# A change to a kernel

A Trainium2 kernel in raw Bass. Each change is traced through the code before it is run; then its result is given, and at the end why.

## The inputs

From the reference program:

~~~python
kernel_name = 'mk_seq_postln_d2_jaxref_r8_37ae21'
~~~

The reference program's inputs, by name, type and shape:

~~~text
L0_attn_x: float32 [4, 1024, 128]
L0_attn_t: float32 [512, 128]
L0_ffn_w_shared_in: float32 [128, 256]
L0_ffn_w_shared_out: float32 [128, 128]
L0_ffn_w1_shared: float32 [128, 256]
L0_ffn_w2: float32 [8, 128, 128]
L0_ffn_w_gate: float32 [128, 8]
L0_ffn_gate_bias: float32 [8]
L1_attn_phazor: float32 [128, 2]
L1_attn_phazor_init: float32 [128, 2]
L1_attn_last_conv_re: float32 [128]
L1_attn_last_conv_im: float32 [128]
L1_ffn_w_shared_in: float32 [128, 256]
L1_ffn_w_shared_out: float32 [128, 128]
L1_ffn_w1_shared: float32 [128, 256]
L1_ffn_w2: float32 [8, 128, 128]
L1_ffn_w_gate: float32 [128, 8]
L1_ffn_gate_bias: float32 [8]
~~~

## The kernel

This version passes the check below. Parts that the changes do not touch are left out, as marked.

~~~python
import numpy as np
import concourse.bass as bass
from concourse import mybir
from contextlib import ExitStack
F32 = mybir.dt.float32
ALU = mybir.AluOpType
ACT = mybir.ActivationFunctionType
AX = mybir.AxisListType
ADD, SUB, MUL = ALU.add, ALU.subtract, ALU.mult
P = 128
BATCH, TIME = 4, 1024
TAPS = 512
CHUNKS = TIME // P
WIDE = BATCH * P
HALF = WIDE // 2
GROUP = 512
TILES = GROUP // P
EXPERTS = 8
HALF_EXPERTS = EXPERTS // 2
EPS = 1e-5
FFT = 1536
BLOCKS = 6
ORDER = [1, 5, 3, 2, 4, 0]
ROOT = float(np.sqrt(3.0) / 2)
ROOT_P = float(1.0 / np.sqrt(P))
GROUPS = 2 * BATCH
UNITS = 2 * GROUPS
ROUTES = 2 * BATCH
NT = 2 * TILES
LOGITS = NT * EXPERTS
DOUBLINGS = 10
SMALL_TABLES = 3
def forward_matrices():
    m = np.zeros((BLOCKS, 4, P, P))
    n2, k2 = np.arange(P)[:, None], np.arange(P)[None, :]
    q_scale = {1: -1, 2: -ROOT, 3: -1, 4: -ROOT, 5: -1}
    for k1 in range(1, 6):
        angle = -2 * np.pi * (k1 + 12 * k2) * n2 / FFT
        c, s, q = np.cos(angle), np.sin(angle), q_scale[k1]
        m[k1] = c, -q * s, s, q * c
    j = np.arange(64)[None, :]
    at0, at6 = -2 * np.pi * 12 * j * n2 / FFT, -2 * np.pi * (6 + 12 * j) * n2 / FFT
    m[0, 0, :, :64], m[0, 2, :, :64] = np.cos(at0), np.sin(at0)
    m[0, 1, :, 64:], m[0, 3, :, 64:] = np.cos(at6), np.sin(at6)
    m[0, 2, :, 0] = np.cos(np.pi * n2[:, 0])
# ... lines 46 to 61 left out
def constants():
    bin0 = np.zeros((P, 2), np.float32)
    bin0[0, 0] = 1.0
    bin0[1:, 1] = 1.0
    return {
        "fwd": np.ascontiguousarray(forward_matrices().transpose(2, 0, 1, 3)),
        "inv": np.ascontiguousarray(inverse_matrices().transpose(2, 0, 1, 3)),
        "ident": np.eye(P, dtype=np.float32),
        "centre": (np.eye(P) - 1.0 / P).astype(np.float32),
        "bin0": bin0,
        "rank": np.tile(np.arange(EXPERTS, 0, -1, dtype=np.float32), (P, NT, 1)),
    }
FWD = ["d06", "E", "d24", "D", "s15", "d15", "A", "B", "H", "F", "re1", "re5", "C", "G", "V1", "V5",
       "re3", "V3", "Em", "Ep", "Fm", "Fp", "V2", "V4", "re2", "re4", "k0", "k6"]
T_DVE = ["delta", "re3", "V3", "A", "re1", "re5", "C", "V1", "V5", "Em", "Ep", "Fm", "Fp", "re2", "re4",
         "k0", "k6"]
INV = ["a", "rm", "cc", "sm", "aR", "t2", "r", "g", "v", "uu", "p", "m", "gv", "s", "um",
       "e", "o", "ep", "t1", "q", "y3", "y0", "y6", "f", "qr", "qm", "w", "y1", "y5", "y7", "y2", "y4"]
U_READY = {1: "V1", 5: "V5", 3: "V3", 2: "re2", 4: "re4", 0: "k6"}
GATE_STEPS = 17
def after(steps, name):
    return steps.index(name) + 1
TURNS = [(kind, half, i) for half in range(2) for kind in "fi" for i in range(BLOCKS)]
ROUTE_SLOT = {1: 2, 3: 3, 5: 4, 7: 5, 9: 6, 11: 7}
TURN_SLOT = {1: (4, 5), 2: (6, 7)}
def channel_turns():
    order = [(1, 0), (1, 1), (1, 2), (1, 3)]
    for n in range(UNITS):
        if 0 <= n - 2 < GROUPS:
            order.append((2, n - 2))
        if 0 <= n - 4 < GROUPS:
            order.append((3, n - 4))
        for k in TURN_SLOT.get(n, ()):
            order.append((1, k))
    return order
CH_TURN = {key: i for i, key in enumerate(channel_turns())}
def build(nc, d, out):
    ctx = ExitStack()
    with ctx:
        def sb(name, shape, dt=F32):
            return ctx.enter_context(nc.sbuf_tensor(name, shape, dt))
        def sem(name):
            return ctx.enter_context(nc.semaphore(name))
        xy = sb("xy", [P, CHUNKS, WIDE])
        y_all = xy[:].rearrange("p n (b c) -> p n b c", b=BATCH)
        out_tok = xy[:].rearrange("p n c -> p (n c)")[:, 0:4 * GROUP].rearrange("p (i t c) -> p i t c", i=4, t=TILES)
# ... lines 108 to 110 left out
        def blocks(ap, n, size):
            return [ap[:, i * size:(i + 1) * size] for i in range(n)]
# ... lines 113 to 126 left out
        h_shared = blocks(first[:, 9216:10240], 2, GROUP)
# ... lines 128 to 133 left out
        ySB = blocks(second[:, 11264:12288], 2, GROUP)
        hs = blocks(third[:, 0:3072], 6, GROUP) + blocks(third[:, 6144:8192], 4, GROUP) + blocks(third[:, 3072:6144], 6, GROUP)
        bin0 = sb("bin0", [P, 2])
        ident = sb("ident", [P, P])
# ... lines 138 to 140 left out
        w_rin = [sb(f"w_rin{l}", [P, 2 * P]) for l in range(2)]
        w_out = [sb(f"w_out{l}", [P, 1 + EXPERTS, P]) for l in range(2)]
        w_gate = [sb(f"w_gate{l}", [P, EXPERTS]) for l in range(2)]
        bias = [sb(f"bias{l}", [P, EXPERTS]) for l in range(2)]
        w_mean = [sb(f"w_mean{l}", [P, 1 + EXPERTS]) for l in range(2)]
        xT = [sb(f"xT{k}", [P, GROUP]) for k in range(GROUPS)]
        tok1 = [sb(f"tok1_{i}", [P, GROUP]) for i in range(2)]
        shifted, expo, key, pick = (sb(n, [P, NT, EXPERTS]) for n in ("shifted", "expo", "key", "pick"))
        gate = sb("gate", [P, 2, EXPERTS, TILES])
        gateT = [sb(f"gateT{i}", [2 * EXPERTS * TILES, P]) for i in range(2)]
        peak, total, rtotal, top, peak2, top2 = (sb(n, [P, NT]) for n in ("peak", "total", "rtotal", "top", "peak2", "top2"))
        junk = sb("junk", [P, 1 + EXPERTS, P])
        ssq, ve, rs = ([sb(f"{n}{i}", [P, TILES]) for i in range(2)] for n in ("ssq", "ve", "rs"))
        ssq3, ve3, rs3 = ([sb(f"{n}{i}", [P, TILES]) for i in range(2)] for n in ("ssq3_", "ve3_", "rs3_"))
        stats1, sums1 = sb("stats1", [P, BATCH * NT, 6]), sb("sums1", [P, BATCH * NT, 2])
        nm1, dm1, qm1, vr1, ve1, rs1, sh1 = (sb(n, [P, BATCH, NT])
                                             for n in ("nm1_", "dm1_", "qm1_", "vr1_", "ve1_", "rs1_", "sh1_"))
        eps = sb("eps", [P, NT])
        half_neg, half_pos = sb("half_neg", [P, NT]), sb("half_pos", [P, 1])
        euler = sb("euler", [P, 1])
        phazor, phazor_init, last = sb("phazor", [P, 2]), sb("phazor_init", [P, 2]), sb("last", [P, 2])
        col = sb("col", [P, 16])
        powers = sb("powers", [P, DOUBLINGS, 4])
        small_tmp = sb("small_tmp", [P, 16])
        cosT, sinT, in_re, in_im = (sb(n, [P, TIME]) for n in ("cosT", "sinT", "in_re", "in_im"))
        ps = [ctx.enter_context(nc.psum_tensor(f"ps{i}", [P, GROUP], F32)) for i in range(8)]
        turn_ps = [ps[turn % 3 + 3 * half] for half in range(2) for turn in range(12)]
        t_ps = [ps[4], ps[5]]
        gate_ps, shared_ps, y_ps, to_tok, to_tok3, to_ch, route_ps = ps[0], ps[1], ps[3], ps[4], ps[5], ps[6], ps[7]
        routed_ps, h_first = ps[2], xT[GROUPS - 1]
        r_logit, r_key, r_rank, r_rest = (route_ps[:, i * LOGITS:(i + 1) * LOGITS].rearrange("p (a e) -> p a e", a=NT)
                                          for i in range(4))
        r_gateT = route_ps[0:2 * EXPERTS * TILES, 256:256 + P]
        gates = nc.dram_tensor("gates", (ROUTES, 2 * EXPERTS * TILES, P), F32).ap()
        x_loaded = [[sem(f"x_loaded{h}_{n}") for n in range(CHUNKS)] for h in range(2)]
        t_loaded, param_loaded = sem("t_loaded"), sem("param_loaded")
        fwd_loaded = [sem(f"fwd_loaded{i}") for i in range(3)]
        inv_loaded, const_loaded = sem("inv_loaded"), sem("const_loaded")
        weights_loaded = [sem(f"weights_loaded{l}") for l in range(2)]
        set_up, rank_set = sem("set_up"), sem("rank_set")
        dve_tab = sem("dve_tab")
        dve_t, fwd_step = sem("dve_t"), [sem(f"fwd_step{h}") for h in range(2)]
        t_block, x_block, t_kept, dve_t0 = sem("t_block"), sem("x_block"), sem("t_kept"), sem("dve_t0")
        products, spectra, z_block, z_kept = sem("products"), sem("spectra"), sem("z_block"), sem("z_kept")
        dve_inv = [sem(f"dve_inv{h}") for h in range(2)]
# ... lines 186 to 191 left out
        gate_written = [sem(f"gate_written{i}") for i in range(2)]
        spread_done = [[sem(f"spread_done{i}_{part}") for part in range(2)] for i in range(2)]
        gate_done, up_done, silu_done, h_done = (sem(n) for n in ("gate_done", "up_done", "silu_done", "h_done"))
        scaled, y_ready, summed, tok_ready = sem("scaled"), sem("y_ready"), sem("summed"), sem("tok_ready")
        squared, pool_ve, pool_rs, normed = sem("squared"), sem("pool_ve"), sem("pool_rs"), sem("normed")
        driven, scanned, turned, subbed = sem("driven"), sem("scanned"), sem("turned"), sem("subbed")
        z_ready, z_added = sem("z_ready"), sem("z_added")
        squared3, pool_ve3, pool_rs3, normed3 = sem("squared3"), sem("pool_ve3"), sem("pool_rs3"), sem("normed3")
        stored = [sem(f"stored{i}") for i in range(4)]
        x_dram = d["L0_attn_x"].rearrange("b (n p) c -> p n b c", p=P)
        out_dram = out.rearrange("b (g n p) c -> p b g n c", p=P, g=2)
        def x_turn(n):
            return CH_TURN[(1, n) if n < GROUPS else (3, n - GROUPS)] + 1
        LN1_STEPS = NT + 5
        SMALL_STEPS = 2 + 4 * (DOUBLINGS - 1) + 6 * SMALL_TABLES
        TABLE_STEPS = 2 * (DOUBLINGS - SMALL_TABLES) + 2
        block = ctx.enter_context(nc.Block())
        @block.sync
        def _(sp):
            sp.dma_start(t_in, d["L0_attn_t"].rearrange("(n p) c -> p n c", p=P)).then_inc(t_loaded, 16)
            for half in range(2):
                b = 2 * half
                for n in (0, 6, 2, 4, 1, 5, 3, 7):
                    sp.dma_start(y_all[:, n, b:b + 2], x_dram[:, n, b:b + 2]).then_inc(x_loaded[half][n], 16)
            sp.dma_start(inv, d["inv"]).then_inc(inv_loaded, 16)
            for l in range(2):
                name = f"L{l}_ffn_"
                sp.dma_start(w_sin[l][:], d[name + "w_shared_in"]).then_inc(weights_loaded[l], 16)
                sp.dma_start(w_rin[l][:], d[name + "w1_shared"]).then_inc(weights_loaded[l], 16)
                sp.dma_start(w_out[l][:, 0], d[name + "w_shared_out"]).then_inc(weights_loaded[l], 16)
                sp.dma_start(w_out[l][:, 1:], d[name + "w2"].rearrange("e h c -> h e c")).then_inc(weights_loaded[l], 16)
                sp.dma_start(w_gate[l][:], d[name + "w_gate"]).then_inc(weights_loaded[l], 16)
                sp.dma_start(bias[l][:], d[name + "gate_bias"].partition_broadcast(P)).then_inc(weights_loaded[l], 16)
            def write_gates(r):
                sp.wait_ge(gate_copied, r + 1)
                sp.dma_start(gates[r], gateT[r % 2][:]).then_inc(gate_written[r % 2], 16)
            def spread_part(n, r, g, part):
                first_row = (2 * g + part) * HALF_EXPERTS * TILES
                rows = gates[r, first_row:first_row + HALF_EXPERTS * TILES].rearrange("a c -> (a c)")
                target = wbc[n % 2][:, part * HALF_EXPERTS:(part + 1) * HALF_EXPERTS]
                sp.dma_start(target.rearrange("p e c -> p (e c)"), rows.partition_broadcast(P)).then_inc(
                    spread_done[n % 2][part], 16)
            def spread_gates(n):
                r, g = n // 2, n % 2
                if g == 0:
                    sp.wait_ge(gate_written[r % 2], 16 * (r // 2 + 1))
                if n >= 2:
                    sp.wait_ge(scaled, EXPERTS * (n - 2) + HALF_EXPERTS)
                spread_part(n, r, g, 0)
                if n >= 2:
                    sp.wait_ge(scaled, EXPERTS * (n - 1))
                spread_part(n, r, g, 1)
            def store(n):
                sp.wait_ge(normed, n + 1)
                b, g = (n - GROUPS) // 2, n % 2
                sp.dma_start(out_dram[:, b, g], out_tok[:, n % 4]).then_inc(stored[n % 4], 16)
            write_gates(0)
            spread_gates(0)
            spread_gates(1)
            write_gates(1)
            spread = 2
            for n in range(UNITS):
                if n - 1 in ROUTE_SLOT:
                    write_gates(ROUTE_SLOT[n - 1])
                written = 2 * sum(k < n for k in ROUTE_SLOT) + 4
                while spread < min(n + 4, written):
                    spread_gates(spread)
                    spread += 1
                if n - 1 >= GROUPS:
                    store(n - 1)
            store(UNITS - 1)
            for i in range(4):
                sp.wait_ge(stored[i], 16 * 2)
        @block.tensor
        def _(pe):
            mm = nc.tensor.matmul
            def filter_block(i):
                k = ORDER[i]
                if i >= 2:
                    pe.wait_ge(t_kept, 2 * (i - 1))
                for o in range(2):
                    for q in range(2):
                        last_ = mm(t_ps[i % 2][:, o * P:(o + 1) * P], fwd[:, k, 2 * o + q, :], t_u[:, k, q, :],
                                   start=(q == 0), stop=(q == 1))
                last_.then_inc(t_block, 1)
            def bank_free(turn):
                if turn % 12 < 3:
                    if turn >= 12:
                        pe.wait_ge(t_kept, 2 * (BLOCKS - 1))
                        pe.wait_ge(dve_t0, 4)
                    return
                kind, half, i = TURNS[turn - 3]
                if kind == "f":
                    pe.wait_ge(products, 2 * (6 * half + i + 1))
                else:
                    pe.wait_ge(z_kept, 2 * (6 * half + i + 1))
            def transform_block(turn):
# ... lines 289 to 297 left out
                for o in range(2):
                    for q in range(2):
                        last_ = mm(turn_ps[turn][:, o * HALF:(o + 1) * HALF], matrix[:, k, 2 * o + q, :], source[q],
                                   start=(q == 0), stop=(q == 1))
                last_.then_inc(done, 1)
            def channels(norm, k):
                turn = CH_TURN[(norm, k)]
                if norm == 1:
                    pe.wait_ge(normed1, k + 1)
                    rows = tok1[k % 2]
                elif norm == 2:
                    pe.wait_ge(normed, k + 1)
                    rows = x2tok[k % 6]
                else:
                    pe.wait_ge(normed3, k + 1)
                    rows = x3tok[k % 2]
                if turn:
                    pe.wait_ge(ch_copied, turn)
                for t in range(TILES):
                    last_ = nc.tensor.transpose(to_ch[:, t * P:(t + 1) * P], rows[:, t * P:(t + 1) * P], ident[:])
                last_.then_inc(ch_ready, 1)
            def tokens(n):
                pe.wait_ge(summed, n + 1)
                if n:
                    pe.wait_ge(normed, n)
                for t in range(TILES):
                    last_ = nc.tensor.transpose(to_tok[:, t * P:(t + 1) * P], ySB[n % 2][:, t * P:(t + 1) * P], ident[:])
                last_.then_inc(tok_ready, 1)
            def tokens3(m):
                pe.wait_ge(subbed, m + 1)
                if m:
                    pe.wait_ge(normed3, m)
                for t in range(TILES):
                    last_ = mm(to_tok3[:, t * P:(t + 1) * P], zT[m % 2][:, t * P:(t + 1) * P], centre[:],
                               start=True, stop=True)
                last_.then_inc(z_ready, 1)
            def logits(r):
                l = r // BATCH
                pe.wait_ge(ch_copied, x_turn(2 * r + 1))
                if r:
                    pe.wait_ge(gate_copied, r)
                for t in range(NT):
                    x = xT[2 * (r % BATCH) + t // TILES]
                    last_ = mm(route_ps[:, t * EXPERTS:(t + 1) * EXPERTS], x[:, (t % TILES) * P:(t % TILES + 1) * P],
                               w_gate[l][:], start=True, stop=True)
                last_.then_inc(logits_done, 1)
            def turn_gates(r):
                pe.wait_ge(dve_gate, (r + 1) * GATE_STEPS)
                nc.tensor.transpose(r_gateT, gate[:].rearrange("p g e t -> p (g e t)"), ident[:]).then_inc(gate_turned, 1)
            def hidden_shared(n):
                l, x = n // GROUPS, xT[n % GROUPS]
                pe.wait_ge(ch_copied, x_turn(n))
                if n == 0:
                    pe.wait_ge(z_kept, 12)
                else:
                    pe.wait_ge(silu_done, 2 * n)
                mm(gate_ps[:], w_sin[l][:, 0:P], x[:], start=True, stop=True).then_inc(gate_done, 1)
                if n:
                    pe.wait_ge(h_done, 2 * n - 1)
                mm(shared_ps[:], w_sin[l][:, P:2 * P], x[:], start=True, stop=True).then_inc(up_done, 1)
            def hidden_routed(n):
                l, x = n // GROUPS, xT[n % GROUPS]
                pe.wait_ge(silu_done, 2 * n + 1)
                mm(gate_ps[:], w_rin[l][:, 0:P], x[:], start=True, stop=True).then_inc(gate_done, 1)
                if n == 1:
                    pe.wait_ge(h_done, 2)
                if n >= 2:
                    pe.wait_ge(scaled, EXPERTS * n)
                mm(routed_ps[:], w_rin[l][:, P:2 * P], x[:], start=True, stop=True).then_inc(up_done, 1)
            def experts(n, between):
                l = n // GROUPS
                pe.wait_ge(centred, (l + 1) * (1 + EXPERTS))
                if n:
                    pe.wait_ge(summed, n)
                else:
                    pe.wait_ge(z_kept, 24)
                pe.wait_ge(h_done, 2 * n + 1)
                mm(y_ps[:], w_out[l][:, 0], h_shared[n % 2], start=True, stop=False)
                for e in range(EXPERTS):
                    pe.wait_ge(scaled, EXPERTS * n + e + 1)
                    last_ = mm(y_ps[:], w_out[l][:, 1 + e], hs[(EXPERTS * n + e) % 16], start=False,
                               stop=(e == EXPERTS - 1))
                    if e == EXPERTS - 1:
                        last_.then_inc(y_ready, 1)
                    if e in between:
                        between[e]()
            def slot(n):
                if 2 <= n + 1 < UNITS:
                    hidden_shared(n + 1)
                if 0 <= n - 2 < GROUPS:
                    channels(2, n - 2)
                if 2 <= n + 1 < UNITS:
                    hidden_routed(n + 1)
                if 0 <= n - 4 < GROUPS:
                    channels(3, n - 4)
                if n:
                    tokens(n - 1)
                between = {}
                if n - 1 in ROUTE_SLOT:
                    between[3] = lambda: turn_gates(ROUTE_SLOT[n - 1])
                if 0 <= n - 3 < GROUPS:
                    between[2] = lambda: tokens3(n - 3)
                if n in TURN_SLOT:
                    between[4] = lambda: channels(1, TURN_SLOT[n][0])
                    between[6] = lambda: channels(1, TURN_SLOT[n][1])
                if n in ROUTE_SLOT:
                    between[7] = lambda: logits(ROUTE_SLOT[n])
                experts(n, between)
            pe.wait_ge(dve_t, len(T_DVE))
            for i in range(4):
                pe.wait_ge(fwd_loaded[i // 2], 16)
                filter_block(i)
            transform_block(0)
            pe.wait_ge(fwd_loaded[2], 16)
            filter_block(4)
            transform_block(1)
            filter_block(5)
            for turn in range(2, 6):
                transform_block(turn)
            pe.wait_ge(inv_loaded, 16)
            for turn in range(6, 13):
                transform_block(turn)
            pe.wait_ge(const_loaded, 16 * 4)
# ... lines 421 to 431 left out
            channels(1, 2)
            transform_block(17)
            channels(1, 3)
            logits(1)
            transform_block(18)
            transform_block(19)
            hidden_shared(1)
            transform_block(20)
            turn_gates(1)
            hidden_routed(1)
            for turn in range(21, 24):
                transform_block(turn)
            pe.wait_ge(weights_loaded[1], 16 * 6)
            for n in range(UNITS):
                slot(n)
            tokens(UNITS - 1)
        @block.scalar
        def _(act):
            run = nc.scalar.activation
            act.dma_start(fwd[:, 1:6:4], d["fwd"][:, 1:6:4]).then_inc(fwd_loaded[0], 16)
            act.dma_start(fwd[:, 2:4], d["fwd"][:, 2:4]).then_inc(fwd_loaded[1], 16)
            act.dma_start(fwd[:, 0:5:4], d["fwd"][:, 0:5:4]).then_inc(fwd_loaded[2], 16)
            act.dma_start(bin0[:], d["bin0"]).then_inc(const_loaded, 16)
            act.dma_start(ident[:], d["ident"]).then_inc(const_loaded, 16)
            act.dma_start(centre[:], d["centre"]).then_inc(const_loaded, 16)
            act.dma_start(rank[:], d["rank"]).then_inc(const_loaded, 16)
            def keep_filter(i):
                k = ORDER[i]
                act.wait_ge(t_block, i + 1)
                run(t_spec[:, k, 0:2], t_ps[i % 2][:, 0:2 * P].rearrange("p (a c) -> p a c", a=2), ACT.Copy).then_inc(t_kept, 1)
                run(t_spec[:, k, 2], t_ps[i % 2][:, 0:P], ACT.Copy).then_inc(t_kept, 1)
            def keep_inverse(turn):
                _, half, i = TURNS[turn]
                act.wait_ge(z_block, 6 * half + i + 1)
                for o in range(2):
                    run(u[half][ORDER[i]][o], turn_ps[turn][:, o * HALF:(o + 1) * HALF], ACT.Copy).then_inc(z_kept, 1)
            def centre_weights(l):
                act.wait_ge(weights_loaded[l], 16 * 6)
                for e in range(1 + EXPERTS):
                    run(junk[:, e], w_out[l][:, e], ACT.Copy, scale=-1.0 / P, accum_out=w_mean[l][:, e:e + 1]).then_inc(mean_found, 1)
                for e in range(1 + EXPERTS):
                    act.wait_ge(mean_found, l * (1 + EXPERTS) + e + 1)
                    run(w_out[l][:, e], w_out[l][:, e], ACT.Identity, bias=w_mean[l][:, e:e + 1]).then_inc(centred, 1)
            def normalise1(k):
                b, g = k // 2, k % 2
                act.wait_ge(pool_ln1, (b + 1) * 3)
                if k >= 2:
                    act.wait_ge(ch_ready, CH_TURN[(1, k - 2)] + 1)
                for t in range(TILES):
                    chunk = g * TILES + t
                    last_ = run(tok1[k % 2][:, t * P:(t + 1) * P], y_all[:, chunk, b, :], ACT.Identity,
                                bias=sh1[:, b, chunk:chunk + 1], scale=rs1[:, b, chunk:chunk + 1])
                last_.then_inc(normed1, 1)
            def copy_channels(norm, k):
                turn = CH_TURN[(norm, k)]
                act.wait_ge(ch_ready, turn + 1)
                if norm == 2:
                    if k >= 4:
                        act.wait_ge(driven, 2 * (k - 3))
                    target = x2T[k % 4]
                else:
                    if norm == 1 and k == GROUPS - 1:
                        act.wait_ge(scaled, EXPERTS)
                    target = xT[k][:]
                run(target, to_ch[:], ACT.Copy).then_inc(ch_copied, 1)
            def silu(n, kind):
                act.wait_ge(gate_done, 2 * n + kind + 1)
                if n:
                    act.wait_ge(h_done, 2 * n + kind - 1)
                run(sil[kind], gate_ps[:], ACT.Silu).then_inc(silu_done, 1)
            def exponentials(r):
                act.wait_ge(dve_gate, r * GATE_STEPS + 3)
                run(expo[:], shifted[:], ACT.Exp).then_inc(exp_done, 1)
            def copy_gates(r):
                act.wait_ge(gate_turned, r + 1)
                if r >= 2:
                    act.wait_ge(gate_written[r % 2], 16 * (r // 2))
                run(gateT[r % 2][:], r_gateT, ACT.Copy).then_inc(gate_copied, 1)
            def token_rows(n):
                if n < GROUPS:
                    return x2tok[n % 6]
                return out_tok[:, n % 4].rearrange("p t c -> p (t c)")
            def squares(n):
                act.wait_ge(tok_ready, n + 1)
                if n >= 2:
                    act.wait_ge(pool_ve, n - 1)
                if 6 <= n < GROUPS:
                    act.wait_ge(z_added, n - 5)
                    act.wait_ge(ch_ready, CH_TURN[(2, n - 6)] + 1)
                if n - GROUPS >= 4:
                    act.wait_ge(stored[n % 4], 16)
                rows = token_rows(n)
                for t in range(TILES):
                    last_ = run(rows[:, t * P:(t + 1) * P], to_tok[:, t * P:(t + 1) * P], ACT.Square, scale=ROOT_P,
                                accum_out=ssq[n % 2][:, t:t + 1])
                last_.then_inc(squared, 1)
            def normalise(n):
                act.wait_ge(pool_rs, n + 1)
                rows = token_rows(n)
                for t in range(TILES):
                    last_ = run(rows[:, t * P:(t + 1) * P], to_tok[:, t * P:(t + 1) * P], ACT.Copy,
                                scale=rs[n % 2][:, t:t + 1])
                last_.then_inc(normed, 1)
            def squares3(m):
                act.wait_ge(z_added, m + 1)
                if m >= 2:
                    act.wait_ge(pool_ve3, m - 1)
                    act.wait_ge(ch_ready, CH_TURN[(3, m - 2)] + 1)
                for t in range(TILES):
                    last_ = run(x3tok[m % 2][:, t * P:(t + 1) * P], to_tok3[:, t * P:(t + 1) * P], ACT.Square,
                                scale=ROOT_P, accum_out=ssq3[m % 2][:, t:t + 1])
                last_.then_inc(squared3, 1)
            def normalise3(m):
                act.wait_ge(pool_rs3, m + 1)
                for t in range(TILES):
                    last_ = run(x3tok[m % 2][:, t * P:(t + 1) * P], to_tok3[:, t * P:(t + 1) * P], ACT.Copy,
                                scale=rs3[m % 2][:, t:t + 1])
                last_.then_inc(normed3, 1)
            def table_products(j):
                n, im = 1 << j, powers[:, j, 1:2]
                act.wait_ge(pool_tab, SMALL_STEPS)
                if j > SMALL_TABLES:
                    act.wait_ge(dve_tab, 2 * (j - SMALL_TABLES))
                run(cosT[:, n:2 * n], sinT[:, 0:n], ACT.Copy, scale=im).then_inc(act_tab, 1)
                run(sinT[:, n:2 * n], cosT[:, 0:n], ACT.Copy, scale=im).then_inc(act_tab, 1)
            def factor_products():
                act.wait_ge(dve_tab, TABLE_STEPS - 2)
                run(in_re[:], sinT[:], ACT.Copy, scale=phazor_init[:, 1:2]).then_inc(act_tab, 1)
                run(in_im[:], sinT[:], ACT.Copy, scale=phazor_init[:, 0:1]).then_inc(act_tab, 1)
            def slot(n):
                if 2 <= n + 1 < UNITS:
                    silu(n + 1, 0)
                if 0 <= n - 2 < GROUPS:
                    copy_channels(2, n - 2)
                if 2 <= n + 1 < UNITS:
                    silu(n + 1, 1)
                if n - 1 in ROUTE_SLOT:
                    exponentials(ROUTE_SLOT[n - 1])
                if 0 <= n - 4 < GROUPS:
                    copy_channels(3, n - 4)
                if n:
                    squares(n - 1)
                if n in TURN_SLOT:
                    normalise1(TURN_SLOT[n][0])
                if n:
                    normalise(n - 1)
                if n - 1 in ROUTE_SLOT:
                    copy_gates(ROUTE_SLOT[n - 1])
                if n in TURN_SLOT:
                    copy_channels(1, TURN_SLOT[n][0])
                    normalise1(TURN_SLOT[n][1])
                if 0 <= n - 3 < GROUPS:
                    squares3(n - 3)
                if n in TURN_SLOT:
                    copy_channels(1, TURN_SLOT[n][1])
                if 0 <= n - 3 < GROUPS:
                    normalise3(n - 3)
                if n == 1:
                    factor_products()
# ... lines 591 to 611 left out
            copy_channels(1, 3)
            exponentials(1)
            table_products(7)
            keep_inverse(18)
            keep_inverse(19)
            silu(1, 0)
            keep_inverse(20)
            copy_gates(1)
            silu(1, 1)
            for turn in range(21, 24):
                keep_inverse(turn)
            table_products(8)
            table_products(9)
            for n in range(UNITS):
                slot(n)
            squares(UNITS - 1)
            normalise(UNITS - 1)
        @block.gpsimd
        def _(pool):
            tt, ts_ = nc.gpsimd.tensor_tensor, nc.gpsimd.tensor_scalar
            pool.dma_start(phazor[:], d["L1_attn_phazor"]).then_inc(param_loaded, 16)
            pool.dma_start(phazor_init[:], d["L1_attn_phazor_init"]).then_inc(param_loaded, 16)
            pool.dma_start(last[:, 0:1], d["L1_attn_last_conv_re"].rearrange("(p o) -> p o", o=1)).then_inc(param_loaded, 16)
            pool.dma_start(last[:, 1:2], d["L1_attn_last_conv_im"].rearrange("(p o) -> p o", o=1)).then_inc(param_loaded, 16)
            nc.gpsimd.memset(half_neg[:], -0.5).then_inc(set_up, 1)
            nc.gpsimd.memset(eps[:], EPS).then_inc(set_up, 1)
            nc.gpsimd.memset(half_pos[:], 0.5).then_inc(set_up, 1)
            nc.gpsimd.memset(euler[:], float(np.e)).then_inc(set_up, 1)
            nc.gpsimd.memset(cosT[:, 0:1], 1.0).then_inc(pool_tab, 1)
            nc.gpsimd.memset(sinT[:, 0:1], 0.0).then_inc(pool_tab, 1)
            zr, zi = powers[:, :, 0], powers[:, :, 1]
            def decay():
# ... lines 644 to 648 left out
                pool.wait_ge(pool_col, 2)
                tt(col[:, 3:4], col[:, 2:3], half_pos[:, 0:1], ALU.pow).then_inc(pool_col, 1)
                tt(col[:, 4:5], col[:, 2:3], half_neg[:, 0:1], ALU.pow).then_inc(pool_col, 1)
                pool.wait_ge(pool_col, 4)
                ts_(powers[:, 0, 0:2], phazor[:], col[:, 4:5], None, MUL).then_inc(pool_col, 1)
                ts_(col[:, 5:6], col[:, 3:4], -1.0, None, MUL).then_inc(pool_col, 1)
                pool.wait_ge(pool_col, 6)
                tt(col[:, 6:7], euler[:, 0:1], col[:, 5:6], ALU.pow).then_inc(pool_col, 1)
                pool.wait_ge(pool_col, 7)
            def square_power(j):
                pool.wait_ge(pool_tab, 2 + 4 * j)
                re, im = zr[:, j:j + 1], zi[:, j:j + 1]
                tt(powers[:, j, 2:3], re, re, MUL).then_inc(pool_tab, 1)
                tt(powers[:, j, 3:4], im, im, MUL).then_inc(pool_tab, 1)
                ts_(powers[:, j + 1, 1:2], re, im, 2.0, MUL, MUL).then_inc(pool_tab, 1)
                pool.wait_ge(pool_tab, 2 + 4 * j + 3)
                tt(zr[:, j + 1:j + 2], powers[:, j, 2:3], powers[:, j, 3:4], SUB).then_inc(pool_tab, 1)
            def small_table(j):
                n, re, im = 1 << j, zr[:, j:j + 1], zi[:, j:j + 1]
                done = 2 + 4 * (DOUBLINGS - 1) + 6 * j
                pool.wait_ge(pool_tab, done)
                ts_(cosT[:, n:2 * n], cosT[:, 0:n], re, None, MUL).then_inc(pool_tab, 1)
                ts_(small_tmp[:, 0:n], sinT[:, 0:n], im, None, MUL).then_inc(pool_tab, 1)
                ts_(sinT[:, n:2 * n], cosT[:, 0:n], im, None, MUL).then_inc(pool_tab, 1)
                ts_(small_tmp[:, 8:8 + n], sinT[:, 0:n], re, None, MUL).then_inc(pool_tab, 1)
                pool.wait_ge(pool_tab, done + 4)
                tt(cosT[:, n:2 * n], cosT[:, n:2 * n], small_tmp[:, 0:n], SUB).then_inc(pool_tab, 1)
                tt(sinT[:, n:2 * n], sinT[:, n:2 * n], small_tmp[:, 8:8 + n], ADD).then_inc(pool_tab, 1)
            def first_state():
                re, im = zr[:, 0:1], zi[:, 0:1]
                tt(col[:, 8:9], last[:, 1:2], im, MUL).then_inc(pool_col, 1)
                tt(col[:, 9:10], last[:, 1:2], re, MUL).then_inc(pool_col, 1)
                tt(col[:, 12:13], last[:, 0:1], re, MUL).then_inc(pool_col, 1)
                tt(col[:, 13:14], last[:, 0:1], im, MUL).then_inc(pool_col, 1)
                pool.wait_ge(pool_col, 11)
                tt(col[:, 10:11], col[:, 12:13], col[:, 8:9], SUB).then_inc(pool_col, 1)
                tt(col[:, 11:12], col[:, 13:14], col[:, 9:10], ADD).then_inc(pool_col, 1)
            def product_sums(half, i):
                k, turn = ORDER[i], 6 * half + i
                pool.wait_ge(products, 2 * (turn + 1))
                p0, p1 = prod[turn % 2]
                tt(spec[half][k][0], p0[:, 0:HALF], p0[:, HALF:2 * HALF], SUB).then_inc(spectra, 1)
                tt(spec[half][k][1], p1[:, 0:HALF], p1[:, HALF:2 * HALF], ADD).then_inc(spectra, 1)
            def scale_shift1(b):
                pool.wait_ge(dve_ln1, (b + 1) * LN1_STEPS)
                tt(ve1[:, b], vr1[:, b], eps[:], ADD).then_inc(pool_ln1, 1)
                pool.wait_ge(pool_ln1, b * 3 + 1)
                tt(rs1[:, b], ve1[:, b], half_neg[:], ALU.pow).then_inc(pool_ln1, 1)
                pool.wait_ge(pool_ln1, b * 3 + 2)
                tt(sh1[:, b], nm1[:, b], rs1[:, b], MUL).then_inc(pool_ln1, 1)
            def root(n):
                pool.wait_ge(squared, n + 1)
                tt(ve[n % 2][:], ssq[n % 2][:], eps[:, 0:TILES], ADD).then_inc(pool_ve, 1)
                pool.wait_ge(pool_ve, n + 1)
                if n >= 2:
                    pool.wait_ge(normed, n - 1)
                tt(rs[n % 2][:], ve[n % 2][:], half_neg[:, 0:TILES], ALU.pow).then_inc(pool_rs, 1)
            def root3(m):
                pool.wait_ge(squared3, m + 1)
                tt(ve3[m % 2][:], ssq3[m % 2][:], eps[:, 0:TILES], ADD).then_inc(pool_ve3, 1)
                pool.wait_ge(pool_ve3, m + 1)
                if m >= 2:
                    pool.wait_ge(normed3, m - 1)
                tt(rs3[m % 2][:], ve3[m % 2][:], half_neg[:, 0:TILES], ALU.pow).then_inc(pool_rs3, 1)
            def drive_state(m):
                lo, hi = m % 2 * GROUP, (m % 2 + 1) * GROUP
                pool.wait_ge(ch_copied, CH_TURN[(2, m)] + 1)
                if m >= 2:
                    pool.wait_ge(subbed, m - 1)
                else:
                    pool.wait_ge(dve_tab, TABLE_STEPS)
                tt(drive[0][m % 2], x2T[m % 4], in_re[:, lo:hi], MUL).then_inc(driven, 1)
                tt(drive[1][m % 2], x2T[m % 4], in_im[:, lo:hi], MUL).then_inc(driven, 1)
            def turn_state(m):
                lo, hi = m % 2 * GROUP, (m % 2 + 1) * GROUP
                pool.wait_ge(scanned, 2 * m + 2)
                tt(drive[0][m % 2], state[0][:, lo:hi], cosT[:, lo:hi], MUL).then_inc(turned, 1)
                tt(drive[1][m % 2], state[1][:, lo:hi], sinT[:, lo:hi], MUL).then_inc(turned, 1)
                pool.wait_ge(turned, 2 * m + 2)
                if m >= 2:
                    pool.wait_ge(z_ready, m - 1)
                tt(zT[m % 2], drive[0][m % 2], drive[1][m % 2], SUB).then_inc(subbed, 1)
            def slot(n):
                if n in (1, 2):
                    scale_shift1(n + 1)
                if n:
                    root(n - 1)
                if 0 <= n - 2 < GROUPS:
                    drive_state(n - 2)
                if 0 <= n - 3 < GROUPS:
                    root3(n - 3)
                if 0 <= n - 2 < GROUPS:
                    turn_state(n - 2)
            decay()
            for j in range(4):
                square_power(j)
            for i in range(BLOCKS):
                product_sums(0, i)
                if 4 + i < DOUBLINGS - 1:
                    square_power(4 + i)
            scale_shift1(0)
            for j in range(SMALL_TABLES):
                small_table(j)
            product_sums(1, 0)
            product_sums(1, 1)
            scale_shift1(1)
            for i in range(2, BLOCKS):
                product_sums(1, i)
            first_state()
            for n in range(UNITS):
                slot(n)
            root(UNITS - 1)
        @block.vector
        def _(dve):
            tt, ts_, stt = nc.vector.tensor_tensor, nc.vector.tensor_scalar, nc.vector.scalar_tensor_tensor
            def filter_sums():
                t = [t_in[:, n, :] for n in range(4)]
                A, C, Em, Ep = (t_w[:, i, :] for i in range(4))
                U = [[t_u[:, k, i, :] for i in range(2)] for k in range(BLOCKS)]
                dve.wait_ge(t_loaded, 16)
                ts_(t[0][0:1, :], t[0][0:1, :], 1.0, None, ADD).then_inc(dve_t, 1)
                dve.wait_ge(dve_t, after(T_DVE, "delta"))
                tt(U[3][0], t[0], t[2], SUB).then_inc(dve_t, 1)
                tt(U[3][1], t[1], t[3], SUB).then_inc(dve_t, 1)
                stt(A, t[2], 0.5, t[0], MUL, ADD).then_inc(dve_t, 1)
                dve.wait_ge(dve_t, after(T_DVE, "A"))
                stt(U[1][0], t[1], ROOT, A, MUL, ADD).then_inc(dve_t, 1)
# ... lines 776 to 794 left out
                def have(*chunks):
                    for n in chunks:
                        dve.wait_ge(x_loaded[half][n], 16)
                def own(name):
                    dve.wait_ge(step, after(FWD, name))
# ... lines 800 to 845 left out
            def keep_filter0():
                i = BLOCKS - 1
                dve.wait_ge(t_block, i + 1)
                dve.wait_ge(const_loaded, 16 * 4)
                tr, ti = t_ps[i % 2][:, 0:P], t_ps[i % 2][:, P:2 * P]
                nc.vector.tensor_copy(t_spec[:, 0, 0, :], tr).then_inc(dve_t0, 1)
                ts_(t_spec[:, 0, 1, :], ti, bin0[:, 1:2], None, MUL).then_inc(dve_t0, 1)
                ts_(t_spec[:, 0, 2, :], ti, bin0[:, 0:1], None, MUL).then_inc(dve_t0, 1)
                dve.wait_ge(dve_t0, 3)
                stt(t_spec[:, 0, 2, :], tr, bin0[:, 1:2], t_spec[:, 0, 2, :], MUL, ADD).then_inc(dve_t0, 1)
                dve.wait_ge(dve_t0, 4)
            def multiply_spectra(half, i):
                k, turn = ORDER[i], 6 * half + i
                bank = turn_ps[TURNS.index(("f", half, i))]
                if half == 0 and k != 0:
                    dve.wait_ge(t_kept, 2 * (i + 1))
                dve.wait_ge(x_block, turn + 1)
                if turn >= 2:
                    dve.wait_ge(spectra, 2 * (turn - 1))
                x = bank[:].rearrange("p (o b c) -> p o b c", o=2, b=2)
                for which in range(2):
                    t = t_spec[:, k, which:which + 2, :].unsqueeze(2).to_broadcast([P, 2, 2, P])
                    tt(prod[turn % 2][which].rearrange("p (o b c) -> p o b c", o=2, b=2), x, t, MUL).then_inc(products, 1)
            def inverse_transform(half, part):
                (R0, R6), (R1, S1), (R2, S2), (R3, S3), (R4, S4), (R5, S5) = u[half]
                a, rm, cc, sm, t2, r, g_, p, v, uu, gv, m, s_, um, aR, e = work[half]
# ... lines 872 to 875 left out
                def own(name):
                    dve.wait_ge(step, after(INV, name))
# ... lines 878 to 941 left out
            def over_experts(ap):
                return ap.unsqueeze(2).to_broadcast([P, NT, EXPERTS])
            def set_rank():
                dve.wait_ge(const_loaded, 16 * 4)
                nc.vector.tensor_copy(r_rank, rank[:]).then_inc(rank_set, 1)
            def best(target, source):
                nc.vector.tensor_reduce(target[:], source, AX.X, ALU.max).then_inc(dve_gate, 1)
            def route_first(r):
                l, done = r // BATCH, r * GATE_STEPS
                def own(n):
                    dve.wait_ge(dve_gate, done + n)
# ... lines 953 to 967 left out
                def own(n):
                    dve.wait_ge(dve_gate, done + n)
# ... lines 970 to 994 left out
            def hidden(n):
                dve.wait_ge(up_done, 2 * n + 1)
                dve.wait_ge(silu_done, 2 * n + 1)
                tt(h_shared[n % 2], shared_ps[:], sil[0], MUL).then_inc(h_done, 1)
                dve.wait_ge(up_done, 2 * n + 2)
                dve.wait_ge(silu_done, 2 * n + 2)
                target = routed_ps if n else h_first
                tt(target[:], routed_ps[:], sil[1], MUL).then_inc(h_done, 1)
            def scale_rows(n, between):
                dve.wait_ge(h_done, 2 * n + 2)
                rows = routed_ps if n else h_first
                if n == 1:
                    dve.wait_ge(z_kept, 24)
                for e in range(EXPERTS):
                    if e % HALF_EXPERTS == 0:
                        dve.wait_ge(spread_done[n % 2][e // HALF_EXPERTS], 16 * (n // 2 + 1))
                    tt(hs[(EXPERTS * n + e) % 16], rows[:], wbc[n % 2][:, e], MUL).then_inc(scaled, 1)
                    if e in between:
                        between[e]()
            def add_input(n):
                dve.wait_ge(y_ready, n + 1)
                if n >= 2:
                    dve.wait_ge(tok_ready, n - 1)
                tt(ySB[n % 2], y_ps[:], xT[n % GROUPS][:], ADD).then_inc(summed, 1)
            def add_tokens(m):
                dve.wait_ge(z_ready, m + 1)
                tt(to_tok3[:], to_tok3[:], x2tok[m % 6], ADD).then_inc(z_added, 1)
            def scan(m):
                lo, hi = m % 2 * GROUP, (m % 2 + 1) * GROUP
                dve.wait_ge(pool_col, 13)
                for part in range(2):
                    dve.wait_ge(driven, 2 * m + part + 1)
                    if m >= 2:
                        dve.wait_ge(turned, 2 * m - 3 + part)
                    if m % 2:
                        dve.wait_ge(scanned, 2 * m - 1 + part)
                    start = state[part][:, lo - 1:lo] if m % 2 else col[:, 10 + part:11 + part]
                    nc.vector.tensor_tensor_scan(state[part][:, lo:hi], col[:, 6:7].to_broadcast([P, GROUP]),
                                                 drive[part][m % 2], start, MUL, ADD).then_inc(scanned, 1)
            def table_sums(j):
                n, re, done = 1 << j, powers[:, j, 0:1], 2 * (j - SMALL_TABLES)
                dve.wait_ge(act_tab, done + 2)
                if done:
                    dve.wait_ge(dve_tab, done)
                stt(cosT[:, n:2 * n], cosT[:, 0:n], re, cosT[:, n:2 * n], MUL, SUB).then_inc(dve_tab, 1)
                stt(sinT[:, n:2 * n], sinT[:, 0:n], re, sinT[:, n:2 * n], MUL, ADD).then_inc(dve_tab, 1)
            def factor_sums():
                dve.wait_ge(act_tab, TABLE_STEPS)
                stt(in_re[:], cosT[:], phazor_init[:, 0:1], in_re[:], MUL, ADD).then_inc(dve_tab, 1)
                stt(in_im[:], cosT[:], phazor_init[:, 1:2], in_im[:], MUL, SUB).then_inc(dve_tab, 1)
            def slot(n):
                if n:
                    add_input(n - 1)
                if n in (1, 2):
                    moments1(n + 1)
                if n - 1 in ROUTE_SLOT:
                    route_first(ROUTE_SLOT[n - 1])
                if 2 <= n + 1 < UNITS:
                    hidden(n + 1)
                if n - 1 in ROUTE_SLOT:
                    route_second(ROUTE_SLOT[n - 1])
                between = {}
                if 0 <= n - 3 < GROUPS:
                    between[2 if n - 1 in ROUTE_SLOT else 7] = lambda: add_tokens(n - 3)
                if 2 <= n + 1 < UNITS:
                    scale_rows(n + 1, between)
                if n == 2:
                    factor_sums()
                if 0 <= n - 2 < GROUPS:
                    scan(n - 2)
# ... lines 1065 to 1092 left out
            table_sums(5)
            multiply_spectra(1, 5)
            route_first(1)
            route_second(1)
            table_sums(6)
            scale_rows(0, {})
            table_sums(7)
            hidden(1)
            inverse_transform(1, 0)
            scale_rows(1, {})
            table_sums(8)
            inverse_transform(1, 1)
            table_sums(9)
            for n in range(UNITS):
                slot(n)
            add_input(UNITS - 1)
INPUTS = ["L0_attn_x", "L0_attn_t", "L0_ffn_w_shared_in", "L0_ffn_w_shared_out", "L0_ffn_w1_shared", "L0_ffn_w2",
          "L0_ffn_w_gate", "L0_ffn_gate_bias", "L1_attn_phazor", "L1_attn_phazor_init", "L1_attn_last_conv_re",
          "L1_attn_last_conv_im", "L1_ffn_w_shared_in", "L1_ffn_w_shared_out", "L1_ffn_w1_shared", "L1_ffn_w2",
          "L1_ffn_w_gate", "L1_ffn_gate_bias"]
def kernel(**inputs):
    import concourse.bacc as bacc
    from concourse.bass_utils import run_bass_kernel_spmd
    nc = bacc.Bacc("TRN2", target_bir_lowering=False, num_devices=1)
    arrays, aps = {}, {}
    for name, value in [(n, inputs[n]) for n in INPUTS] + list(constants().items()):
        a = np.ascontiguousarray(value)
        arrays[f"in_{name}"] = a
        aps[name] = nc.dram_tensor(f"in_{name}", a.shape, mybir.dt.from_np(a.dtype), kind="ExternalInput").ap()
    out = nc.dram_tensor("out_0", (BATCH, TIME, P), F32, kind="ExternalOutput").ap()
    build(nc, aps, out)
# ... lines 1124 to 1126 left out
~~~

## The check

Each version is built for the chip and then run in the instruction-level simulator with its race detector on. The run must end, and the outputs must be finite and agree with the reference within bounds. A version can fail by a data race, a semaphore race, a deadlock, NaN or inf, wrong values, a read of memory that it has not written, or a refusal by the build. The simulator fills memory that was never written with NaN and refuses most reads of bytes that still belong to an earlier tile.

## Change 1, to the kernel above

~~~diff
--- before.py
+++ after.py
@@ -27,6 +27,8 @@
 UNITS = 2 * GROUPS
 ROUTES = 2 * BATCH
 NT = 2 * TILES
+LAST = UNITS - 1
+PARTS = 2
 LOGITS = NT * EXPERTS
 DOUBLINGS = 10
 SMALL_TABLES = 3
@@ -167,6 +169,7 @@
         turn_ps = [ps[turn % 3 + 3 * half] for half in range(2) for turn in range(12)]
         t_ps = [ps[4], ps[5]]
         gate_ps, shared_ps, y_ps, to_tok, to_tok3, to_ch, route_ps = ps[0], ps[1], ps[3], ps[4], ps[5], ps[6], ps[7]
+        last_y, last_tok = [ps[3], ps[0]], [ps[4], ps[5]]
         routed_ps, h_first = ps[2], xT[GROUPS - 1]
         r_logit, r_key, r_rank, r_rest = (route_ps[:, i * LOGITS:(i + 1) * LOGITS].rearrange("p (a e) -> p a e", a=NT)
                                           for i in range(4))
@@ -259,9 +262,12 @@
                     spread += 1
                 if n - 1 >= GROUPS:
                     store(n - 1)
-            store(UNITS - 1)
+            for part in range(PARTS):
+                sp.wait_ge(normed, LAST + part + 1)
+                tiles = slice(part * TILES // PARTS, (part + 1) * TILES // PARTS)
+                sp.dma_start(out_dram[:, BATCH - 1, 1, tiles], out_tok[:, LAST % 4, tiles]).then_inc(stored[LAST % 4], 16)
             for i in range(4):
-                sp.wait_ge(stored[i], 16 * 2)
+                sp.wait_ge(stored[i], 16 * (2 if i != LAST % 4 else 1 + PARTS))
         @block.tensor
         def _(pe):
             mm = nc.tensor.matmul
@@ -381,6 +387,24 @@
                         last_.then_inc(y_ready, 1)
                     if e in between:
                         between[e]()
+            def last_experts():
+                pe.wait_ge(summed, LAST)
+                pe.wait_ge(h_done, 2 * LAST + 2)
+                for part in range(PARTS):
+                    at = slice(part * GROUP // PARTS, (part + 1) * GROUP // PARTS)
+                    mm(last_y[part][:, at], w_out[1][:, 0], h_shared[LAST % 2][:, at], start=True, stop=False)
+                    for e in range(EXPERTS):
+                        pe.wait_ge(scaled, EXPERTS * LAST + e + 1)
+                        last_ = mm(last_y[part][:, at], w_out[1][:, 1 + e], hs[(EXPERTS * LAST + e) % 16][:, at], start=False,
+                                   stop=(e == EXPERTS - 1))
+                    last_.then_inc(y_ready, 1)
+            def last_tokens(part):
+                pe.wait_ge(summed, LAST + part + 1)
+                if part == 0:
+                    pe.wait_ge(normed, LAST)
+                for t in range(part * TILES // PARTS, (part + 1) * TILES // PARTS):
+                    last_ = nc.tensor.transpose(last_tok[part][:, t * P:(t + 1) * P], ySB[LAST % 2][:, t * P:(t + 1) * P], ident[:])
+                last_.then_inc(tok_ready, 1)
             def slot(n):
                 if 2 <= n + 1 < UNITS:
                     hidden_shared(n + 1)
@@ -402,7 +426,10 @@
                     between[6] = lambda: channels(1, TURN_SLOT[n][1])
                 if n in ROUTE_SLOT:
                     between[7] = lambda: logits(ROUTE_SLOT[n])
-                experts(n, between)
+                if n == LAST:
+                    last_experts()
+                else:
+                    experts(n, between)
             pe.wait_ge(dve_t, len(T_DVE))
             for i in range(4):
                 pe.wait_ge(fwd_loaded[i // 2], 16)
@@ -444,7 +471,8 @@
             pe.wait_ge(weights_loaded[1], 16 * 6)
             for n in range(UNITS):
                 slot(n)
-            tokens(UNITS - 1)
+            for part in range(PARTS):
+                last_tokens(part)
         @block.scalar
         def _(act):
             run = nc.scalar.activation
@@ -531,6 +559,23 @@
                 for t in range(TILES):
                     last_ = run(rows[:, t * P:(t + 1) * P], to_tok[:, t * P:(t + 1) * P], ACT.Copy,
                                 scale=rs[n % 2][:, t:t + 1])
+                last_.then_inc(normed, 1)
+            def last_squares(part):
+                act.wait_ge(tok_ready, LAST + part + 1)
+                if part == 0:
+                    act.wait_ge(pool_ve, LAST - 1)
+                    act.wait_ge(stored[LAST % 4], 16)
+                rows = token_rows(LAST)
+                for t in range(part * TILES // PARTS, (part + 1) * TILES // PARTS):
+                    last_ = run(rows[:, t * P:(t + 1) * P], last_tok[part][:, t * P:(t + 1) * P], ACT.Square, scale=ROOT_P,
+                                accum_out=ssq[LAST % 2][:, t:t + 1])
+                last_.then_inc(squared, 1)
+            def last_normalise(part):
+                act.wait_ge(pool_rs, LAST + part + 1)
+                rows = token_rows(LAST)
+                for t in range(part * TILES // PARTS, (part + 1) * TILES // PARTS):
+                    last_ = run(rows[:, t * P:(t + 1) * P], last_tok[part][:, t * P:(t + 1) * P], ACT.Copy,
+                                scale=rs[LAST % 2][:, t:t + 1])
                 last_.then_inc(normed, 1)
             def squares3(m):
                 act.wait_ge(z_added, m + 1)
@@ -624,8 +669,9 @@
             table_products(9)
             for n in range(UNITS):
                 slot(n)
-            squares(UNITS - 1)
-            normalise(UNITS - 1)
+            for part in range(PARTS):
+                last_squares(part)
+                last_normalise(part)
         @block.gpsimd
         def _(pool):
             tt, ts_ = nc.gpsimd.tensor_tensor, nc.gpsimd.tensor_scalar
@@ -703,6 +749,14 @@
                 if n >= 2:
                     pool.wait_ge(normed, n - 1)
                 tt(rs[n % 2][:], ve[n % 2][:], half_neg[:, 0:TILES], ALU.pow).then_inc(pool_rs, 1)
+            def last_root(part):
+                at = slice(part * TILES // PARTS, (part + 1) * TILES // PARTS)
+                pool.wait_ge(squared, LAST + part + 1)
+                tt(ve[LAST % 2][:, at], ssq[LAST % 2][:, at], eps[:, at], ADD).then_inc(pool_ve, 1)
+                pool.wait_ge(pool_ve, LAST + part + 1)
+                if part == 0:
+                    pool.wait_ge(normed, LAST - 1)
+                tt(rs[LAST % 2][:, at], ve[LAST % 2][:, at], half_neg[:, at], ALU.pow).then_inc(pool_rs, 1)
             def root3(m):
                 pool.wait_ge(squared3, m + 1)
                 tt(ve3[m % 2][:], ssq3[m % 2][:], eps[:, 0:TILES], ADD).then_inc(pool_ve3, 1)
@@ -757,7 +811,8 @@
             first_state()
             for n in range(UNITS):
                 slot(n)
-            root(UNITS - 1)
+            for part in range(PARTS):
+                last_root(part)
         @block.vector
         def _(dve):
             tt, ts_, stt = nc.vector.tensor_tensor, nc.vector.tensor_scalar, nc.vector.scalar_tensor_tensor
@@ -1016,6 +1071,12 @@
                 if n >= 2:
                     dve.wait_ge(tok_ready, n - 1)
                 tt(ySB[n % 2], y_ps[:], xT[n % GROUPS][:], ADD).then_inc(summed, 1)
+            def last_input(part):
+                at = slice(part * GROUP // PARTS, (part + 1) * GROUP // PARTS)
+                dve.wait_ge(y_ready, LAST + part + 1)
+                if part == 0:
+                    dve.wait_ge(tok_ready, LAST - 1)
+                tt(ySB[LAST % 2][:, at], last_y[part][:, at], xT[LAST % GROUPS][:, at], ADD).then_inc(summed, 1)
             def add_tokens(m):
                 dve.wait_ge(z_ready, m + 1)
                 tt(to_tok3[:], to_tok3[:], x2tok[m % 6], ADD).then_inc(z_added, 1)
@@ -1105,7 +1166,8 @@
             table_sums(9)
             for n in range(UNITS):
                 slot(n)
-            add_input(UNITS - 1)
+            for part in range(PARTS):
+                last_input(part)
 INPUTS = ["L0_attn_x", "L0_attn_t", "L0_ffn_w_shared_in", "L0_ffn_w_shared_out", "L0_ffn_w1_shared", "L0_ffn_w2",
           "L0_ffn_w_gate", "L0_ffn_gate_bias", "L1_attn_phazor", "L1_attn_phazor_init", "L1_attn_last_conv_re",
           "L1_attn_last_conv_im", "L1_ffn_w_shared_in", "L1_ffn_w_shared_out", "L1_ffn_w1_shared", "L1_ffn_w2",
~~~

### Trace

1. The hunks, in diff order.
 - Constants `LAST` = 15 and `PARTS` = 2.
 - Aliases `last_y` = ps[3], ps[0] and `last_tok` = ps[4], ps[5].
 - Sync: the last store becomes two, on `normed` and `stored[3]`, with a final count of 48.
 - Tensor: `last_experts` replaces `experts(15)`, and `last_tokens(part)` replaces `tokens(15)`.
 - Scalar: `last_squares` and `last_normalise` in two parts (`ssq[1]`, `rs[1]`, `out_tok[:, 3]`).
 - GpSimd: `last_root` in two parts (`ve[1]`, `rs[1]`).
 - Vector: `last_input` in two parts (`ySB[1]`, `xT[7]`).

2. Counters. Before the tail, units 0..14 give `y_ready`, `summed`, `tok_ready`, `squared`, `pool_ve`, `pool_rs` and `normed` a count of 15 each, because unit 14's steps sit in each engine's `slot(15)`. Each part adds one, so part 0 reaches 16 and part 1 reaches 17. Every consumer waits `LAST + part + 1`, which is 16 and then 17. No other wait on these counters needs more than 15. The counts agree.

3. Waits lost with `experts(15, between)`. The old call waited `centred` 18, `summed` 15 and `h_done` 31. The new one waits `summed` 15 and `h_done` 32. `centred` 18 was already met on this queue by `experts(8)` and later units, and `w_out[1]` is not written after that. At n = 15 the callbacks need 14 or 15 in `ROUTE_SLOT`, 12 below 8, or 15 in `TURN_SLOT`. None holds, so the dropped `between` is empty.

4. Does ps[0] still hold live gate data when part 1 begins? Its last writer is `hidden_routed(15)`, in the tensor engine's `slot(14)`. Its last reader is `silu(15, 1)`, which raises `silu_done` to 32. In `hidden(15)` the vector queue waits `silu_done` 2*15+2 = 32 before the multiply that raises `h_done` to 32. `pe.wait_ge(h_done, 2 * LAST + 2)` therefore orders the reuse after that read. ps[0] is free.

5. ps[3] in part 0: the previous reader is `add_input(14)`, which raises `summed` to 15, and `last_experts` waits for that. Part 0 writes columns 0:256 of ps[3] and part 1 writes 256:512 of ps[0]. By the Trainium skill's PSUM page, a first matmul clears written bits over its whole bank in the quadrants it writes. Could part 1's `start=True` disturb part 0? The banks differ and each holds a single group of nine matmuls, so no clear reaches the other sum. While part 1 accumulates in ps[0], `last_input(0)` reads ps[3], so there is no two-engine access to one bank.

6. Operands of part 1. `hs[(120 + e) % 16]` is slots 8..15, `h_shared[1]` is unit 15's, and `scaled` 121..128 is waited. There is no unit 16, so nothing rewrites these slots between the two passes. Widths are 256 columns on both sides, legal for one matmul. Each part's `y_ready` rides on its e = 7 matmul, and the skill has matmuls complete in order.

7. `last_input`. Part 0 overwrites half of `ySB[1]`, last read by `tokens(13)`. The wait is `tok_ready` 14, exactly units 0..13. Part 1 inherits that wait on the same queue and writes the other half. `tokens(14)` reads `ySB[0]`. Part 1 reads ps[0] after `y_ready` 17, the completion of all matmuls there. `xT[7]` is no longer written. The vector instruction has one PSUM input and one SBUF input, which is legal.

8. `last_tokens`. Part 0 reuses ps[4], whose reader is `normalise(14)`; `normed` 15 is waited. Part 1 uses columns 256:512 of ps[5], formerly `to_tok3`. Who touched it last? `add_tokens(7)`, `squares3(7)` and `normalise3(7)`, all in slot 10, ending at `normed3` 8. `channels(3, 7)` in the tensor engine's `slot(11)` waits `normed3` 8, and `squares3` waits `z_added`. The bank is idle. Part 1's transposes may run while Scalar reads ps[4]; that is a different bank.

9. Scalar tail. `last_squares(0)` waits `pool_ve` 14, so unit 13's read of `ssq[1]` is done, and `stored[3]` 16, the store of unit 11 from `out_tok[:, 3]`. These cover part 1 too, on the same queue. Part 0 covers tiles 0 and 1 from ps[4]; part 1 covers tiles 2 and 3 from ps[5]. The written columns match `last_tokens`. While the part 0 store reads tiles 0:2 of `out_tok`, Scalar writes tiles 2:4, disjoint bytes.

10. `last_root`. Part 0 works on `ve[1][:, 0:2]`, raises `pool_ve` to 16, waits 16 and waits `normed` 14 before rewriting `rs[1]`, last read by `normalise(13)`. Part 1 touches columns 2:4 and waits 17 before the power step. Its rewrite of `rs[1]` cannot hit part 0's read: different columns, and `squared` 17 comes after `last_normalise(0)` in Scalar's FIFO. All operands are in SBUF, so GpSimd never touches PSUM.

11. Store. Unit 15 maps to b = 3, g = 1, and `out_dram[:, 3, 1, 0:2]` and `[2:4]` match `out_tok[:, 3, tiles]`, each [128, 2, 128]. `stored[3]` receives unit 11's 16 and then two more 16s. The skill warns about two in-flight DMAs sharing one semaphore with an intermediate threshold. Here the only thresholds are 16, met before either part can issue because `last_squares(0)` gates `normed` 16, and 48, the full total. The other three reach 32 from two stores each. No ambiguity results.

12. Can the tail block? Sequence: `experts(14)`, `add_input(14)`, `tokens(14)`, both `last_experts` parts, then `last_tokens(0)`. `hidden(15)` and `scale_rows(15)` run in the vector engine's `slot(14)`, fed by `hidden_shared(15)` and `hidden_routed(15)` ahead of `experts(14)`. `last_squares(1)` follows `last_normalise(0)`, which needs only part 0's root. No wait points forward to its own successor.

13. Some functions are left out in part (`transform_block`, `inverse_transform` and others), but they run before the tail, and the verdict does not rest on them. The riskiest new access is part 1's accumulation in ps[0], closed by `pe.wait_ge(h_done, 2 * LAST + 2)`; next is ps[5], closed by `normed3` 8. No fault was met, so the forecast is a pass.

Verdict before the run: it passes the check (chance of passing: 95 in 100).

### Result

The version passed the check. It also gave the right result on a Trainium2 chip.

## Why change 1 passed

A near version failed with a data race:

~~~text
PsumBankConflict: PSUM bank conflict (core 0): DVE READ(ps3) and the earlier PE WRITE(ps3) both use PSUM bank 3, partitions 0-31, and nothing orders them: the earlier instruction is PE instruction #597 and engine DVE is only synchronized with PE instructions through #588.
Prior Instruction I-1223 :  PE Matmult wait:S[scaled]>=128 out=[dt.float32@ps3_set+256:[[512, 128], [1, 256]]] in=[dt.float32@third_set+5888:[[8704, 128], [1, 256]], dt.float32@w_out1_set+1024:[[1152, 128], [1, 128]]] start_tensor_calc=False stop_tensor_calc=True tile_size=(128, 128) tile_position=(0, 0)  update:S[y_ready]++1
[cut]
~~~

From that version to this one (the hunks that bear on the fault; 3 others are left out):

~~~diff
--- before.py
+++ after.py
@@ -170,4 +170,5 @@
         t_ps = [ps[4], ps[5]]
         gate_ps, shared_ps, y_ps, to_tok, to_tok3, to_ch, route_ps = ps[0], ps[1], ps[3], ps[4], ps[5], ps[6], ps[7]
+        last_y, last_tok = [ps[3], ps[0]], [ps[4], ps[5]]
         routed_ps, h_first = ps[2], xT[GROUPS - 1]
         r_logit, r_key, r_rank, r_rest = (route_ps[:, i * LOGITS:(i + 1) * LOGITS].rearrange("p (a e) -> p a e", a=NT)
@@ -389,11 +390,11 @@
             def last_experts():
                 pe.wait_ge(summed, LAST)
-                pe.wait_ge(h_done, 2 * LAST + 1)
+                pe.wait_ge(h_done, 2 * LAST + 2)
                 for part in range(PARTS):
                     at = slice(part * GROUP // PARTS, (part + 1) * GROUP // PARTS)
-                    mm(y_ps[:, at], w_out[1][:, 0], h_shared[LAST % 2][:, at], start=True, stop=False)
+                    mm(last_y[part][:, at], w_out[1][:, 0], h_shared[LAST % 2][:, at], start=True, stop=False)
                     for e in range(EXPERTS):
                         pe.wait_ge(scaled, EXPERTS * LAST + e + 1)
-                        last_ = mm(y_ps[:, at], w_out[1][:, 1 + e], hs[(EXPERTS * LAST + e) % 16][:, at], start=False,
+                        last_ = mm(last_y[part][:, at], w_out[1][:, 1 + e], hs[(EXPERTS * LAST + e) % 16][:, at], start=False,
                                    stop=(e == EXPERTS - 1))
                     last_.then_inc(y_ready, 1)
@@ -1076,5 +1077,5 @@
                 if part == 0:
                     dve.wait_ge(tok_ready, LAST - 1)
-                tt(ySB[LAST % 2][:, at], y_ps[:, at], xT[LAST % GROUPS][:, at], ADD).then_inc(summed, 1)
+                tt(ySB[LAST % 2][:, at], last_y[part][:, at], xT[LAST % GROUPS][:, at], ADD).then_inc(summed, 1)
             def add_tokens(m):
                 dve.wait_ge(z_ready, m + 1)
~~~

The easiest place to break was the overlap that the split creates: the vector engine adds part 0 while the tensor engine still accumulates part 1. `last_y, last_tok = [ps[3], ps[0]], [ps[4], ps[5]]` keeps the two in different banks.

The near version wrote both halves through `y_ps`. Its message names a DVE read of ps3 against the PE matmul at `ps3_set+256` that carries `y_ready`, which is part 1's last. DVE was synchronized through #588 and the write is #597; the difference of nine is exactly part 1's one shared and eight expert matmuls. Disjoint columns did not help. The rule is in both the message and the Trainium skill's PSUM page: two engines in one bank and quadrant must be ordered, whatever the columns.

Moving part 1 to ps[0] creates a new duty, since `silu(15, 1)` reads that bank. `pe.wait_ge(h_done, 2 * LAST + 2)` waits for 32, and the multiply behind that count waited `silu_done` 32. The near version's 31 would not cover that read by itself, but part 1's matmuls also come after part 0's waits on `scaled` up to 128, and `scale_rows(15)` follows that multiply on the vector queue, so the read is covered either way; 31 together with ps[0] was not run. Part 1's transposes use ps[5] for the same reason; one shared transpose bank is a likely further conflict, not run separately.

The trace in hindsight. The forecast was right. Step 5 decided it: the bank split is what the near version lacked. The `h_done` 32 wait of step 4 does order the reuse of ps[0], but the `scaled` waits order it too, and the reported fault was in ps3.

Step 2 is false in part: "unit 14's steps sit in each engine's `slot(15)`". `experts(14)`, which raises `y_ready` to 15, runs in the tensor engine's `slot(14)`. The count of 15 before the tail still holds.

The recounts of steps 3 to 12 stand: `hs` slots 8..15, `scaled` 121..128, `normed3` 8, `stored[3]` 48 and 32 for the others. The result settles the doubts about ps[0], ps[5], the split store and blocking, and the chip run gave the right result. Step 13 set the left-out functions aside; no step rested on them.

To carry over. When an accumulation is split so that one half is read while the other is still being written, check that the halves lie in different PSUM banks or quadrants, not merely different columns. For each borrowed bank, find its last reader and the wait whose count covers that read.
